# A change to a kernel

A Trainium2 kernel in raw Bass. Each change is traced through the code before it is run; then its result is given, and at the end why.

## The inputs

From the reference program:

~~~python
kernel_name = 'mk_xattn_seq_d4_seqx_r8_0faa02'
~~~

The reference program's inputs, by name, type and shape:

~~~text
x: float32 [8, 128, 256]
ctx_2048: float32 [8, 128, 256]
mask_BxS2_bf1: bool [8, 128]
mask_Bx1xSxS2_ff0: float32 [8, 1, 128, 128]
L0_xattn_w_q: float32 [256, 256]
L0_xattn_w_k: float32 [256, 256]
L0_xattn_w_v: float32 [256, 256]
L0_xattn_w_o: float32 [256, 256]
L0_xattn_alpha: float32 []
L1_xattn_ln1_w: float32 [256]
L1_xattn_ln1_b: float32 [256]
L1_xattn_q_w: float32 [256, 256]
L1_xattn_q_b: float32 [256]
L1_xattn_k_w: float32 [256, 256]
L1_xattn_k_b: float32 [256]
L1_xattn_v_w: float32 [256, 256]
L1_xattn_v_b: float32 [256]
L1_xattn_cproj_w: float32 [256, 256]
L1_xattn_cproj_b: float32 [256]
L1_xattn_ln2_w: float32 [256]
L1_xattn_ln2_b: float32 [256]
L1_xattn_fc_w: float32 [256, 1024]
L1_xattn_fc_b: float32 [1024]
L1_xattn_proj_w: float32 [1024, 256]
L1_xattn_proj_b: float32 [256]
L2_xattn_Wq: float32 [256, 256]
L2_xattn_bq: float32 [256]
L2_xattn_Wk: float32 [256, 64]
L2_xattn_bk: float32 [64]
L2_xattn_Wv: float32 [256, 64]
L2_xattn_bv: float32 [64]
L2_xattn_Wo: float32 [256, 256]
L2_xattn_bo: float32 [256]
L2_xattn_gamma: float32 [256]
L2_xattn_beta: float32 [256]
L3_xattn_ln1_scale: float32 [256]
L3_xattn_ln1_offset: float32 [256]
L3_xattn_wq1: float32 [256, 2048]
L3_xattn_bq1: float32 [2048]
L3_xattn_wk1: float32 [256, 2048]
L3_xattn_bk1: float32 [2048]
L3_xattn_wv1: float32 [256, 2048]
L3_xattn_bv1: float32 [2048]
L3_xattn_wo1: float32 [2048, 256]
L3_xattn_bo1: float32 [256]
L3_xattn_bias_k1: float32 [1, 1, 16, 128]
L3_xattn_bias_v1: float32 [1, 1, 16, 128]
L3_xattn_ln2_scale: float32 [256]
L3_xattn_ln2_offset: float32 [256]
L3_xattn_wq2: float32 [256, 2048]
L3_xattn_bq2: float32 [2048]
L3_xattn_wk2: float32 [256, 2048]
L3_xattn_bk2: float32 [2048]
L3_xattn_wv2: float32 [256, 2048]
L3_xattn_bv2: float32 [2048]
L3_xattn_wo2: float32 [2048, 256]
L3_xattn_bo2: float32 [256]
L3_xattn_bias_k2: float32 [1, 1, 16, 128]
L3_xattn_bias_v2: float32 [1, 1, 16, 128]
L3_xattn_ln_mlp_scale: float32 [256]
L3_xattn_ln_mlp_offset: float32 [256]
L3_xattn_w_fc1: float32 [256, 1024]
L3_xattn_b_fc1: float32 [1024]
L3_xattn_w_fc2: float32 [1024, 256]
L3_xattn_b_fc2: float32 [256]
~~~

## The kernel

This version passes the check below. Parts that the changes do not touch are left out, as marked.

~~~python
import concourse.bass as bass
from concourse import mybir
from contextlib import ExitStack
F32 = mybir.dt.float32
R32 = mybir.dt.float32r
U8 = mybir.dt.uint8
ALU = mybir.AluOpType
ACT = mybir.ActivationFunctionType
AX_X = mybir.AxisListType.X
P = 128
D = 256
KT = D // P
NB = 4
HALVES = 2
B = NB * HALVES
TOK = NB * P
INNER = 4 * D
MT = INNER // P
LN_EPS, LN2_EPS = 1e-5, 1e-6
BIG = 2.0 ** 127
EXPS = 3
# ... lines 22 to 54 left out
    return sum(engine in f[1] for f in fills[:n])
def products(pe, out, left, right, begin, end):
    (lh, ll), (rh, rl) = left, right
    pe.matmul(out, lh, rh, start=begin, stop=False)
    pe.matmul(out, ll, rh, start=False, stop=False)
    return pe.matmul(out, lh, rl, start=False, stop=end)
def network(nc, a, out):
    ctx = ExitStack()
    with ctx:
        def sb(name, shape, dt=F32, where=ctx):
            return where.enter_context(nc.sbuf_tensor(name, shape, dt))
        banks = [ctx.enter_context(nc.psum_tensor(f"bank{i}", [P, 512], F32)) for i in range(8)]
        Sb, Tb, Ab, Ob = banks[0:2], banks[2:4], banks[4:6], banks[6:8]
        atA, nA = place(STACK_A)
# ... lines 69 to 75 stand in the diff
        stats = sb("stats", [P, B, 6])
        mv = sb("mv", [P, B, 2])
        rstd = sb("rstd", [P, B])
        var = sb("var", [P, B])
        neg_half = sb("neg_half", [P, B])
# ... lines 81 to 96 stand in the diff
        w2 = [sb(f"w2_{n}", [P, 2, KT, D], R32, s1) for n in "qko"]
        w2v = sb("w2v", [P, 2, KT, 64], R32, s1)
        hmask1 = sb("hmask1", [P, 8], F32, s1)
# ... lines 100 to 107 stand in the diff
        s0 = ExitStack()
        stage = [sb(f"stage{i}", [P, KT, D], F32, s0) for i in range(4)]
        stage1 = [sb(f"stage1_{i}", [P, KT, D], F32, s0) for i in range(7)]
        stage_v = sb("stage_v", [P, KT, 64], F32, s0)
# ... lines 112 to 118 stand in the diff
        names0 = ["L0_xattn_w_q", "L0_xattn_w_k", "L0_xattn_w_v", "L0_xattn_w_o"]
        names1 = ["L1_xattn_q_w", "L1_xattn_k_w", "L1_xattn_v_w", "L1_xattn_cproj_w",
                  "L2_xattn_Wq", None, "L2_xattn_Wo"]
        sem = lambda n: ctx.enter_context(nc.semaphore(n))
        loaded = [sem(f"w0_loaded{i}") for i in range(4)]
        loaded1 = [sem(f"w1_loaded{i}") for i in range(7)]
        wk2_loaded, wv2_loaded = sem("wk2_loaded"), sem("wv2_loaded")
        fc_loaded, pj_loaded = sem("fc_loaded"), sem("pj_loaded")
        stacked, rows_loaded = sem("stacked"), sem("rows_loaded")
        consts, dve_step, act_step = sem("consts"), sem("dve_step"), sem("act_step")
# ... lines 129 to 133 left out
        cleared = sem("cleared")
        with nc.Block() as block:
            @block.sync
            def _(sp):
                for n in range(4):
                    sp.dma_start(stage[n][:, :, :], a[names0[n]].rearrange("(k p) n -> p k n", p=P)).then_inc(loaded[n], 16)
                for n in range(7):
                    if n == 5:
                        for k in range(KT):
                            for q in range(4):
                                sp.dma_start(stage1[5][:, k, :].rearrange("p (h g d) -> p h g d", h=8, g=4)[:, :, q, :],
                                             a["L2_xattn_Wk"][k * P:(k + 1) * P, :].rearrange("p (h d) -> p h d", d=8)
                                             ).then_inc(wk2_loaded, 16)
                        continue
                    sp.dma_start(stage1[n][:, :, :], a[names1[n]].rearrange("(k p) n -> p k n", p=P)).then_inc(loaded1[n], 16)
                sp.dma_start(stage_v[:, :, :], a["L2_xattn_Wv"].rearrange("(k p) n -> p k n", p=P)).then_inc(wv2_loaded, 16)
                sp.dma_start(stage_fc[:, :, :], a["L1_xattn_fc_w"].rearrange("(k p) n -> p k n", p=P)).then_inc(fc_loaded, 16)
                sp.dma_start(stage_pj[:, :, :], a["L1_xattn_proj_w"].rearrange("(m p) n -> p m n", p=P)).then_inc(pj_loaded, 16)
                sp.wait_ge(rows_loaded, 16 * (len(ROWS) + 2))
            @block.scalar
            def _(act):
# ... lines 155 to 178 left out
                for n in range(7):
# ... lines 180 to 185 left out
                    nc.scalar.activation((w1 + w2)[n][:, 0], stage1[n][:, :, :], ACT.Copy).then_inc(high1, 1)
                act.wait_ge(wv2_loaded, 16)
                nc.scalar.activation(w2v[:, 0], stage_v[:, :, :], ACT.Copy).then_inc(high1, 1)
                act.wait_ge(fc_loaded, 16)
                nc.scalar.activation(fcw[:, 0], stage_fc[:, :, :], ACT.Copy).then_inc(high1, 1)
                act.wait_ge(pj_loaded, 16)
                nc.scalar.activation(pjw[:, 0], stage_pj[:, :, :], ACT.Copy).then_inc(high1, 1)
# ... lines 193 to 217 stand in the diff
                dve.wait_ge(wo_high, 1)
                nc.vector.tensor_tensor(w0[3][:, 1], Ab[0][:, :].rearrange("p (k n) -> p k n", k=KT),
                                        w0[3][:, 0].bitcast(F32), ALU.subtract).then_inc(wo_low, 1)
                for n, (full, dst) in enumerate(((Sb[0], m0w), (Sb[1], v0w))):
                    dve.wait_ge(m_high, n + 1)
# ... lines 223 to 239 left out
            def _(pe):
# ... lines 241 to 262 left out
                nc.tensor.transpose(Tb[0][:, 0:nA], stackA[0:nA, :], ident[0:nA, 0:nA]).then_inc(cols_turned, 1)
                nc.tensor.transpose(Tb[1][:, 0:nB], stackB[0:nB, :], ident[0:nB, 0:nB]).then_inc(cols_turned, 1)
        cT = sb("cT", [P, 2, KT, TOK], R32, s1)
        qT = sb("qT", [P, 2, KT, TOK], R32, s1)
        kT = sb("kT", [P, 2, KT, TOK], R32, s1)
        km = sb("km", [P, 2, 2, 4, TOK], R32, s1)
# ... lines 269 to 277 stand in the diff
        s1.close()
# ... lines 279 to 289 stand in the diff
            L["G"] = L["hg"] * NB
            L["kfill"] = first(A_FILLS, f"k{n}")
            L["heads_kt"] = P // L["hd"]
        def T_free(pe, fills, n):
            if n >= 2:
                pe.wait_ge(S["T_act"], n - 1)
                if splits_in(fills, n - 1):
                    pe.wait_ge(S["T_dve"], splits_in(fills, n - 1))
# ... lines 298 to 340 left out
        def A_high(act, dst, n, bias=None):
# ... lines 342 to 348 left out
        def A_low(dve, dst, n, bias=None):
            for mt in range(KT):
# ... lines 351 to 357 left out
                i.then_inc(S["A_dve"], 1)
        def attend_pe(pe, L):
            G = L["G"]
            def scores(i):
                hg, b = divmod(i, NB)
# ... lines 363 to 382 stand in the diff
                T_free(pe, T_FILLS, n)
                pe.wait_ge(S["P_ready"], L["S"] + i + 1)
                for h in range(4):
                    last = nc.tensor.transpose(Tb[n % 2][:, h * P:(h + 1) * P], E[:, (L["S"] + i) % EXPS, h, :], ident[:, :])
                last.then_inc(S["T_full"], 1)
            def values(i):
                hg, b = divmod(i, NB)
                o_n, w = L["O"] + hg, L["hd"] + 1
                pe.wait_ge(S["T_act"], L["T"] + i + 1)
                if b == 0:
                    pe.wait_ge(S["O_read"], o_n - 1)
                bank = Ob[o_n % 2][:, 0:NB * 4 * w].rearrange("p (b h d) -> p b h d", b=NB, h=4)
# ... lines 395 to 397 left out
                last.then_inc(S["pv_done"], 1)
# ... lines 399 to 402 left out
                    turn_probs(i - 2)
                if i >= 3:
                    values(i - 3)
        def attend_act(act, L):
# ... lines 407 to 415 stand in the diff
            act.wait_ge(S["T_full"], t + 1)
# ... lines 417 to 441 stand in the diff
        def mask_high(pool, L, hg):
            if L["km"] + hg >= 2:
                pool.wait_ge(S["S_full"], km_used(L, hg))
            for h in range(4):
                kt, j = divmod(hg * 4 + h, L["heads_kt"])
                nc.gpsimd.tensor_scalar(km[:, (L["km"] + hg) % 2, 0, h, :], kT[:, 0, kt, :].bitcast(F32), L["hmask"][:, j:j + 1],
                                        1.0, ALU.mult, ALU.mult).then_inc(S["km_high"], 1)
        def attend_dve(dve, L):
            w = L["hd"] + 1
            def normalise(hg):
                o_n = L["O"] + hg
                dve.wait_ge(S["pv_done"], L["S"] + NB * (hg + 1))
                dve.wait_ge(S["O_read"], o_n)
                bank = Ob[o_n % 2][:, 0:NB * 4 * w].rearrange("p (b h d) -> p b h d", b=NB, h=4)
                nc.vector.reciprocal(r1[:, :, :], bank[:, :, :, w - 1]).then_inc(S["vstep"], 1)
                steps[0] += 1
                dve.wait_ge(S["vstep"], steps[0])
                dst = o[:, :, hg * 4 * L["hd"]:(hg + 1) * 4 * L["hd"]].rearrange("p b (h d) -> p b h d", h=4)
# ... lines 460 to 471 stand in the diff
        norms = [0]
        def norm(dve, src, dst, nb, w):
            for b in range(nb):
                nc.vector.bn_stats(stats[:, b], src(b)).then_inc(S["vstep"], 1)
            steps[0] += nb
            dve.wait_ge(S["vstep"], steps[0])
            for b in range(nb):
                nc.vector.bn_aggr(mv[:, b], stats[:, b]).then_inc(S["var_ready"], 1)
# ... lines 480 to 492 left out
            nc.gpsimd.tensor_tensor(rstd[:, 0:nb], var[:, 0:nb], neg_half[:, 0:nb], ALU.pow).then_inc(S["rstd_ready"], 1)
        psteps = [0]
        S["pool_step"] = sem("pool_step")
        def mlp_pe(pe, fills, n, o_n):
# ... lines 497 to 503 left out
            def down(m):
# ... lines 505 to 508 left out
                for b in range(NB):
                    bank = Ob[(o_n + b // 2) % 2][:, (b % 2) * D:(b % 2 + 1) * D]
# ... lines 511 to 533 left out
                nc.vector.tensor_tensor(gT[:, m % 2, 1], g[:, m % 2], gT[:, m % 2, 0].bitcast(F32), ALU.subtract).then_inc(S["g_low"], 1)
        def mlp_add(dve, o_n):
            dve.wait_ge(S["g_used"], MT)
            for f in range(2):
                nc.vector.tensor_tensor(xh[:, 2 * f:2 * f + 2], Ob[(o_n + f) % 2][:, :].rearrange("p (b d) -> p b d", b=2),
                                        xh[:, 2 * f:2 * f + 2], ALU.add).then_inc(S["O_read"], 1)
        fT = {n: first(T_FILLS, n) for n in ("c", "x", "p0", "z1", "ctx1", "z2", "x2", "ctx2")}
        fA = {n: first(A_FILLS, n) for n in ("q0", "v0", "k1", "v1", "q1", "o1", "k2", "v2", "fc", "q2", "o2")}
        with nc.Fori(0, HALVES) as half:
            with nc.Block() as block:
                @block.sync
# ... lines 545 to 552 stand in the diff
                    turn(pe, o, T_FILLS, fT["c"])
                    pe.wait_ge(S["x_loaded"], 16)
                    turn(pe, xh, T_FILLS, fT["x"])
                    pe.wait_ge(S["T_act"], 4)
                    pe.wait_ge(S["T_dve"], 4)
                    project_T(pe, m0w, aT, A_FILLS, fA["q0"])
                    project(pe, v0w, D, cT, A_FILLS, fA["v0"])
                    pe.wait_ge(S["A_act"], 2)
                    pe.wait_ge(S["A_dve"], 2)
# ... lines 562 to 571 left out
                        last = nc.tensor.transpose(Tb[fT["p0"] % 2][:, b * P:(b + 1) * P], E[:, 0, b, :], ident[:, :])
# ... lines 573 to 575 left out
                    for b in range(NB):
                        if b >= 2:
                            pe.wait_ge(S["O_read"], b - 1)
                        last = pe.matmul(Ob[b % 2][:, 0:D + 1], PT[:, 0, b, :], v0[:, b, :], start=True, stop=True)
                        last.then_inc(S["O_full" if b < NB - 1 else "pv_done"], 1)
                    pe.wait_ge(S["norm_ready"], NB)
                    turn(pe, z, T_FILLS, fT["z1"])
                    pe.wait_ge(S["T_act"], fT["z1"] + KT)
                    pe.wait_ge(S["T_dve"], splits_in(T_FILLS, fT["z1"] + KT))
# ... lines 585 to 591 stand in the diff
                    pe.wait_ge(S["T_act"], fT["ctx1"] + KT)
                    pe.wait_ge(S["T_dve"], splits_in(T_FILLS, fT["ctx1"] + KT))
                    project(pe, w1[3], D, aT, A_FILLS, fA["o1"])
                    project_T(pe, w2[1], cT, A_FILLS, fA["k2"])
                    project(pe, w2v, 64, cT, A_FILLS, fA["v2"])
                    pe.wait_ge(S["norm_ready"], 2 * NB)
                    turn(pe, z, T_FILLS, fT["z2"])
                    pe.wait_ge(S["T_act"], fT["z2"] + KT)
                    pe.wait_ge(S["T_dve"], splits_in(T_FILLS, fT["z2"] + KT))
# ... lines 601 to 607 left out
                    pe.wait_ge(S["A_dve"], read_by(A_FILLS, fA["q2"] + KT, "V"))
                    attend_pe(pe, LAYERS[2])
                    pe.wait_ge(S["O_read"], LAYERS[2]["O"] + 8)
                    turn(pe, o, T_FILLS, fT["ctx2"])
                    pe.wait_ge(S["T_act"], fT["ctx2"] + KT)
                    pe.wait_ge(S["T_dve"], splits_in(T_FILLS, fT["ctx2"] + KT))
                    project(pe, w2[2], D, aT, A_FILLS, fA["o2"])
                @block.scalar
                def _(act):
# ... lines 617 to 623 stand in the diff
                    a_free(act, "q0", 2)
                    split_high(act, aT, fT["z1"])
                    act.wait_ge(S["S_full"], 1)
                    A_high(act, qT, fA["q1"], "L1_xattn_q_b")
                    attend_act(act, LAYERS[1])
                    a_free(act, "q1", 2)
                    split_high(act, aT, fT["ctx1"])
                    act.wait_ge(S["km_high"], 16)
                    act.wait_ge(S["km_low"], 16)
# ... lines 633 to 644 left out
                def _(pool):
                    psteps[0] = 0
                    power(pool, 1, NB, LN_EPS)
                    pool.wait_ge(S["norm_ready"], NB)
                    nc.gpsimd.tensor_tensor(xh[:, :, :], xh[:, :, :], row("L1_xattn_cproj_b")[:, None, :].broadcast_to([P, NB, D]),
                                            ALU.add).then_inc(S["x_biased"], 1)
                    pool.wait_ge(S["A_act"], read_by(A_FILLS, fA["k1"] + KT, "A"))
                    for hg in range(4):
                        mask_high(pool, LAYERS[1], hg)
                    power(pool, 2, NB, LN_EPS)
                    pool.wait_ge(S["norm_ready"], 2 * NB)
                    nc.gpsimd.tensor_tensor(xh[:, :, :], xh[:, :, :], row("L1_xattn_proj_b")[:, None, :].broadcast_to([P, NB, D]),
                                            ALU.add).then_inc(S["x_biased"], 1)
                    pool.wait_ge(S["A_act"], read_by(A_FILLS, fA["k2"] + KT, "A"))
                    for hg in range(2):
                        mask_high(pool, LAYERS[2], hg)
                    pool.wait_ge(S["T_full"], fT["x2"] + KT)
                    pool.wait_ge(S["O_read"], LAYERS[2]["O"])
                    nc.gpsimd.tensor_tensor(xh[:, :, :], xh[:, :, :], row("L2_xattn_bo")[:, None, :].broadcast_to([P, NB, D]),
                                            ALU.add).then_inc(S["x_biased"], 1)
                    for hg in range(2, 8):
                        mask_high(pool, LAYERS[2], hg)
                    power(pool, 3, NB, LN2_EPS)
                @block.vector
# ... lines 669 to 679 stand in the diff
                    for f in range(2):
# ... lines 681 to 687 stand in the diff
                        dve.wait_ge(S["A_full"], n + 1)
                        nc.vector.tensor_tensor(v1[:, 2 * f:2 * f + 2, :, 0:16], Ab[n % 2][:, :].rearrange("p (b h d) -> p b h d", b=2, d=16),
                                                row("L1_xattn_v_b").rearrange("p (h d) -> p h d", d=16)[:, None].broadcast_to([P, 2, 16, 16]),
                                                ALU.add).then_inc(S["A_dve"], 1)
                    for b in range(NB):
                        if b < NB - 1:
                            dve.wait_ge(S["O_full"], b + 1)
                        else:
                            dve.wait_ge(S["pv_done"], 1)
# ... lines 697 to 699 left out
                        nc.vector.tensor_scalar(r0[:, b:b + 1], r0[:, b:b + 1], alpha[:, 0:1], None, ALU.mult).then_inc(S["vstep"], 1)
# ... lines 701 to 750 left out
                    for b in range(NB):
                        nc.vector.scalar_tensor_tensor(out=x_all[:, bass.ds(half * NB + b, 1), :], in0=z[:, b:b + 1], scalar=rstd[:, b:b + 1],
                                                       in1=row("L2_xattn_beta")[:, None, :], op0=ALU.mult, op1=ALU.add).then_inc(S["x_out"], 1)
            for each in S.values():
                nc.sync.sem_clear(each)
            nc.all_engine_barrier()
        s3 = ExitStack()
        cT3 = sb("cT3", [P, 2, KT, B * P], R32, s3)
        hT3 = sb("hT3", [P, 2, KT, B * P], R32, s3)
        t3 = ExitStack()
# ... lines 761 to 766 stand in the diff
        wo3 = sb("wo3", [P, 2, HG3, D], R32, s3)
        v_row = sb("v_row", [P, HG3 * P], F32, s3)
        bias_v_row = sb("bias_v_row", [P, HG3 * P], F32, s3)
        qT3 = sb("qT3", [P, 2, 2, B * P], R32, s3)
        kT3 = sb("kT3", [P, 2, 2, B, T3], R32, s3)
        vf = sb("vf", [P, 2, 2, HG3 * P], F32, s3)
        v3 = sb("v3", [P, 2, B, HG3 * P], R32, s3)
        E3 = sb("E3", [P, EXPS, 3, T3], F32, s3)
        PT3 = sb("PT3", [P, 2, 2, 3 * P], R32, s3)
        ctxT3 = sb("ctxT3", [P, 2, HG3, B * P], R32, s3)
        mx3 = sb("mx3", [P, EXPS, 3], F32, s3)
        nm3 = sb("nm3", [P, EXPS, 3], F32, s3)
# ... lines 779 to 831 left out
        sem = lambda n: ctx.enter_context(nc.semaphore(f"{n}3"))
# ... lines 833 to 837 left out
        def attention3(att):
            names = {n: f"L3_xattn_{n}{att + 1}" for n in ("wq", "wk", "wv", "wo", "bv", "bias_v")}
            ln_w, ln_b, bo = f"L3_xattn_ln{att + 1}_scale", f"L3_xattn_ln{att + 1}_offset", f"L3_xattn_bo{att + 1}"
            cols = colsA[:, atA["L3_xattn_bq1"]:atA["L3_xattn_bq1"] + 4 * H3] if att == 0 else colsB[:, 0:4 * H3]
            cols = cols.rearrange("p (k h) -> p k h", k=4)
            turns = ([("c", f) for f in range(4)] if att == 0 else []) + [("h", f) for f in range(4)]
# ... lines 844 to 849 stand in the diff
                def _(pe):
                    for n, (what, f) in enumerate(turns):
                        if (what, f) == ("c", 0):
                            pe.wait_ge(S["c_loaded"], 16)
                        if (what, f) == ("h", 0):
                            pe.wait_ge(S["norm_ready"], B)
                        if n >= 2:
                            pe.wait_ge(S["T_act"], n - 1)
                            pe.wait_ge(S["T_dve"], n - 1)
                        kt, half = divmod(f, 2)
                        src = c3 if what == "c" else z3
                        for b in range(NB):
                            last = nc.tensor.transpose(Tb[n % 2][:, b * P:(b + 1) * P],
                                                       src[:, half * NB + b, kt * P:(kt + 1) * P], ident[:, :])
# ... lines 864 to 869 stand in the diff
                        act.wait_ge(S["T_full"], n + 1)
                        nc.scalar.activation(dst[:, 0, kt, half * TOK:(half + 1) * TOK], Tb[n % 2][:, :], ACT.Copy).then_inc(S["T_act"], 1)
                @block.gpsimd
                def _(pool):
                    psteps[0] = 0
# ... lines 875 to 880 stand in the diff
                    norm(dve, lambda b: x_all[:, b], z3, B, row(ln_w))
                    for b in range(B):
                        nc.vector.scalar_tensor_tensor(out=z3[:, b], in0=z3[:, b], scalar=rstd[:, b:b + 1], in1=row(ln_b),
                                                       op0=ALU.mult, op1=ALU.add).then_inc(S["norm_ready"], 1)
                    for n, (what, f) in enumerate(turns):
                        kt, half = divmod(f, 2)
                        dst = cT3 if what == "c" else hT3
                        part = (kt, slice(half * TOK, (half + 1) * TOK))
                        dve.wait_ge(S["T_act"], n + 1)
                        nc.vector.tensor_tensor(dst[:, 1, part[0], part[1]], Tb[n % 2][:, :],
                                                dst[:, 0, part[0], part[1]].bitcast(F32), ALU.subtract).then_inc(S["T_dve"], 1)
# ... lines 892 to 896 left out
            with nc.Block() as block:
                @block.sync
                def _(sp):
                    def load_pair(p):
                        at = bass.ds(p * HG3 * P, HG3 * P)
                        for n, (w, t) in enumerate((("wq", wst[0]), ("wk", wst[1]), ("wv", wst[2]))):
                            reached(sp, N["w_low"], p * 3 + (n - 2))
                            sp.dma_start(t[:, :, :], a[names[w]][:, at].rearrange("(k p) n -> p k n", p=P)).then_inc(N[w + "_loaded"], 16)
                        reached(sp, N["v_low"], p * NV)
                        sp.dma_start(v_row[:, :], a[names["bv"]][at][None, :].broadcast_to([P, HG3 * P])).then_inc(N["rows_loaded"], 16)
                        sp.dma_start(bias_v_row[:, :], a[names["bias_v"]].rearrange("a b h k -> (a b h k)")[at][None, :]
                                     .broadcast_to([P, HG3 * P])).then_inc(N["rowb_loaded"], 16)
                    def load_out(p):
                        reached(sp, N["wo_low"], p * 1)
                        sp.dma_start(wo_st[:, :, :], a[names["wo"]][bass.ds(p * HG3 * P, HG3 * P), :].rearrange("(h p) n -> p h n", p=P)
                                     ).then_inc(N["wo_loaded"], 16)
                    load_pair(0)
                    load_out(0)
                    load_pair(1)
                    with sp.Fori(1, PAIRS - 1) as p:
                        load_out(p)
                        load_pair(p + 1)
                    load_out(PAIRS - 1)
                @block.gpsimd
                def _(pool):
# ... lines 922 to 949 left out
                def _(act):
                    def do(p):
                        for step in steps_of(p):
# ... lines 953 to 959 left out
                            elif what in ("q", "k"):
                                bank, n = fill3(p, step)
# ... lines 962 to 965 left out
                                if what == "q":
                                    nc.scalar.activation(qT3[:, h, 0, j * TOK:(j + 1) * TOK], Ab[bank][:, :], ACT.Identity,
                                                         bias=c).then_inc(N["A_act"], 1)
                                else:
                                    nc.scalar.activation(kT3[:, h, 0, j * NB:(j + 1) * NB, 0:P],
                                                         Ab[bank][:, :].rearrange("p (b t) -> p b t", b=NB), ACT.Identity,
                                                         bias=c).then_inc(N["A_act"], 1)
# ... lines 973 to 977 left out
                            elif what == "S":
# ... lines 979 to 982 left out
                                for b in range(GROUPS3[j][1] - GROUPS3[j][0]):
                                    last = nc.scalar.activation(E3[:, g_ % EXPS, b, 0:P + 1], Sb[g_ % 2][:, b * T3:b * T3 + P + 1], ACT.Exp,
                                                                scale=SCALE3, bias=nm3[:, g_ % EXPS, b:b + 1],
# ... lines 986 to 993 left out
                            elif what == "PV" and j >= 1:
# ... lines 995 to 998 left out
                                nc.scalar.activation(ctxT3[:, 0, h, (j - 1) * TOK:j * TOK], Ob[j - 1][:, :], ACT.Identity,
                                                     bias=const(3, p + dp, h)).then_inc(N["ctx_high"], 1)
                    passes(act, do)
                @block.vector
                def _(dve):
                    def do(p):
# ... lines 1005 to 1011 left out
                        for step in steps_of(p):
# ... lines 1013 to 1018 left out
                            elif what in ("q", "k"):
                                bank, n = fill3(p, step)
                                dve.wait_ge(N["A_act"], high3(p, step))
                                c = const(0 if what == "q" else 1, p + dp, h)
                                if what == "q":
                                    high, low, full = (qT3[:, h, 0, j * TOK:(j + 1) * TOK], qT3[:, h, 1, j * TOK:(j + 1) * TOK], Ab[bank][:, :])
                                else:
                                    high, low = kT3[:, h, 0, j * NB:(j + 1) * NB, 0:P], kT3[:, h, 1, j * NB:(j + 1) * NB, 0:P]
                                    full = Ab[bank][:, :].rearrange("p (b t) -> p b t", b=NB)
# ... lines 1028 to 1035 left out
                            elif what == "v":
                                bank, n = fill3(p, step)
# ... lines 1038 to 1043 left out
                            elif what == "S":
# ... lines 1045 to 1047 left out
                                bank = Sb[g_ % 2][:, 0:nb * T3].rearrange("p (b t) -> p b t", b=nb)[:, :, 0:P + 1]
# ... lines 1049 to 1065 left out
                            elif what == "out":
                                bank, n = fill3(p, step)
# ... lines 1068 to 1073 left out
                def _(pe):
                    def do(p):
                        for step in steps_of(p):
                            what, dp, h, j = step
                            if what in ("q", "k", "v", "out"):
                                bank, n = fill3(p, step)
# ... lines 1080 to 1135 left out
                            elif what == "out":
# ... lines 1137 to 1139 left out
                                for e in range(2):
                                    b = 2 * j + e
                                    for hh in range(HG3):
                                        last = products(pe, Ab[bank][:, e * D:(e + 1) * D], pair(ctxT3, hh, slice(b * P, (b + 1) * P)),
                                                        pair(wo3, hh), hh == 0, hh == HG3 - 1)
                                last.then_inc(N["A_full"], 1)
                    passes(pe, do)
            for each in N.values():
# ... lines 1148 to 1153 stand in the diff
                for i, name in enumerate(ROWS3):
                    act.dma_start(rows[:, i, :], a[name][None, :].broadcast_to([P, D])).then_inc(rows_in, 16)
                act.wait_ge(rows_in, 16 * len(ROWS3))
            @block.gpsimd
            def _(pool):
                nc.gpsimd.memset(kT3[:, :, :, :, P + 1:T3].bitcast(F32), 0.0)
# ... lines 1160 to 1187 stand in the diff
        with nc.Fori(0, HALVES) as half:
            with nc.Block() as block:
                @block.vector
                def _(dve):
                    steps[0] = norms[0] = 0
                    nc.vector.tensor_copy(xh[:, :, :], x_all[:, bass.ds(half * NB, NB), :]).then_inc(S["x_copied"], 1)
                    dve.wait_ge(S["x_copied"], 1)
                    norm(dve, lambda b: xh[:, b], z, NB, row("L3_xattn_ln_mlp_scale"))
                    for b in range(NB):
                        nc.vector.scalar_tensor_tensor(out=z[:, b], in0=z[:, b], scalar=rstd[:, b:b + 1], in1=row("L3_xattn_ln_mlp_offset"),
                                                       op0=ALU.mult, op1=ALU.add).then_inc(S["norm_ready"], 1)
                    split_low(dve, aT, 0)
                    mlp_dve(dve)
                    dve.wait_ge(S["x_biased"], 1)
                    mlp_add(dve, 0)
                @block.gpsimd
                def _(pool):
                    psteps[0] = 0
                    power(pool, 1, NB, LN_EPS)
                    pool.wait_ge(S["norm_ready"], NB)
                    nc.gpsimd.tensor_tensor(xh[:, :, :], xh[:, :, :], row("L3_xattn_b_fc2")[:, None, :].broadcast_to([P, NB, D]),
                                            ALU.add).then_inc(S["x_biased"], 1)
                @block.scalar
                def _(act):
                    split_high(act, aT, 0)
                    mlp_act(act, MLP_A, 0, ACT.Gelu, "L3_xattn_b_fc1")
                @block.tensor
                def _(pe):
                    pe.wait_ge(S["norm_ready"], NB)
                    turn(pe, z, MLP_T, 0)
                    pe.wait_ge(S["T_act"], KT)
                    pe.wait_ge(S["T_dve"], KT)
                    mlp_pe(pe, MLP_A, 0, 0)
                @block.sync
                def _(sp):
                    sp.wait_ge(S["O_read"], 2)
                    sp.dma_start(out[bass.ds(half * NB, NB)].rearrange("b t d -> t b d"), xh[:, :, :]).then_inc(S["stored"], 16)
                    sp.wait_ge(S["stored"], 16)
# ... lines 1226 to 1244 left out
~~~

## The check

Each version is built for the chip and then run in the instruction-level simulator with its race detector on. The run must end, and the outputs must be finite and agree with the reference within bounds. A version can fail by a data race, a semaphore race, a deadlock, NaN or inf, wrong values, a read of memory that it has not written, or a refusal by the build. The simulator fills memory that was never written with NaN and refuses most reads of bytes that still belong to an earlier tile.

## Change 1, to the kernel above

~~~diff
--- before.py
+++ after.py
@@ -69,7 +69,6 @@
         atB, nB = place(STACK_B)
         x_all = sb("x_all", [P, B, D])
         ident = sb("ident", [P, P])
-        identR = sb("identR", [P, P], R32)
         colsA = sb("colsA", [P, nA])
         colsB = sb("colsB", [P, nB])
         rows = sb("rows", [P, len(ROWS), D])
@@ -81,16 +80,17 @@
         def mlp_memory(where, tag):
             return (sb("xh" + tag, [P, NB, D], F32, where), sb("z" + tag, [P, NB, D], F32, where),
                     sb("aT" + tag, [P, 2, KT, TOK], R32, where), sb("g" + tag, [P, 2, TOK], F32, where),
-                    sb("gT" + tag, [P, 2, 2, TOK], R32, where), sb("fcw" + tag, [P, 2, KT, INNER], R32, where),
-                    sb("pjw" + tag, [P, 2, MT, D], R32, where))
+                    sb("gT" + tag, [P, 2, 2, TOK], R32, where))
         def row(name):
             return rows[:, (ROWS if name in ROWS else ROWS3).index(name), :]
         def col(name, i):
             return colsA[:, atA[name] + i:atA[name] + i + 1]
         def pair(t, *idx):
             return t[(slice(None), 0) + idx], t[(slice(None), 1) + idx]
+        fcw = sb("fcw", [P, 2, KT, INNER], R32)
+        pjw = sb("pjw", [P, 2, MT, D], R32)
         s1 = ExitStack()
-        xh, z, aT, g, gT, fcw, pjw = mlp_memory(s1, "_half")
+        xh, z, aT, g, gT = mlp_memory(s1, "_half")
         m0w = sb("m0w", [P, 2, KT, D], R32, s1)
         v0w = sb("v0w", [P, 2, KT, D], R32, s1)
         w1 = [sb(f"w1_{n}", [P, 2, KT, D], R32, s1) for n in "qkvo"]
@@ -100,8 +100,6 @@
         hmask2 = sb("hmask2", [P, 16], F32, s1)
         bv2 = sb("bv2", [P, 64], F32, s1)
         alpha = sb("alpha", [P, 1], F32, s1)
-        one_row = sb("one_row", [P, P], R32, s1)
-        key_mask = sb("key_mask", [P, TOK], R32, s1)
         v0 = sb("v0", [P, NB, D + 1], F32, s1)
         v1 = sb("v1", [P, NB, 16, 17], F32, s1)
         v2 = sb("v2", [P, NB, 8, 9], F32, s1)
@@ -112,7 +110,6 @@
         w0 = [sb(f"w0_{n}", [P, 2, KT, D], R32, s0) for n in "qkvo"]
         stackA = sb("stackA", [P, P], F32, s0)
         stackB = sb("stackB", [P, P], F32, s0)
-        ones = sb("ones", [P, P], F32, s0)
         stage_fc = sb("stage_fc", [P, KT, INNER], F32, s0)
         stage_pj = sb("stage_pj", [P, MT, D], F32, s0)
         s0.close()
@@ -193,25 +190,18 @@
             @block.gpsimd
             def _(pool):
                 nc.gpsimd.memset(ident[:, :], 0.0).then_inc(cleared, 1)
-                nc.gpsimd.memset(ones[:, :], 0.0).then_inc(cleared, 1)
                 nc.gpsimd.memset(neg_half[:, :], -0.5)
                 pool.wait_ge(cleared, 1)
                 nc.gpsimd.affine_select(out=ident[:, :], in_=ident[:, :], compare_op=ALU.not_equal, fill=1.0,
                                         base=0, pattern=[[-1, P]], channel_multiplier=1).then_inc(consts, 1)
-                pool.wait_ge(cleared, 2)
-                nc.gpsimd.memset(ones[0:1, :], 1.0).then_inc(consts, 1)
                 nc.gpsimd.memset(v0[:, :, D:D + 1], 1.0)
                 nc.gpsimd.memset(v1[:, :, :, 16:17], 1.0)
                 nc.gpsimd.memset(v2[:, :, :, 8:9], 1.0)
             @block.vector
             def _(dve):
                 dve.wait_ge(consts, 1)
-                nc.vector.tensor_copy(identR[:, :], ident[:, :])
                 nc.vector.tensor_reduce(hmask1[:, :], ident[:, :].rearrange("p (h d) -> p h d", d=16), AX_X, ALU.add)
                 nc.vector.tensor_reduce(hmask2[:, :], ident[:, :].rearrange("p (h d) -> p h d", d=8), AX_X, ALU.add)
-                dve.wait_ge(consts, 2)
-                nc.vector.tensor_copy(one_row[:, :], ones[:, :])
-                nc.vector.memset(key_mask[:, :].bitcast(F32), 0.0)
                 for n in range(3):
                     dve.wait_ge(high0, n + 1)
                     nc.vector.tensor_tensor(w0[n][:, 1], stage[n][:, :, :], w0[n][:, 0].bitcast(F32), ALU.subtract).then_inc(low0, 1)
@@ -269,9 +259,9 @@
         E = sb("E", [P, EXPS, 4, P], F32, s1)
         PT = sb("PT", [P, 2, 4, P], F32, s1)
         o = sb("o", [P, NB, D], F32, s1)
-        mask2f = g[:, 0, :].rearrange("p (b t) -> p b t", b=NB)
-        mask2 = sb("mask2", [P, 2, NB, P], R32, s1)
-        mask1b = sb("mask1b", [1, TOK], U8, s1)
+        mask1b = sb("mask1b", [P, NB, P], U8, s1)
+        masks = {1: sb("mask1", [P, NB, P], F32, s1), 2: sb("mask2", [P, NB, P], F32, s1)}
+        nm = sb("nm", [P, EXPS, 4], F32, s1)
         mx = sb("mx", [P, EXPS, 4], F32, s1)
         r0 = sb("r0", [P, NB], F32, s1)
         r1 = sb("r1", [P, NB, 4], F32, s1)
@@ -279,11 +269,11 @@
         sem = lambda n: ctx.enter_context(nc.semaphore(n))
         S = {n: sem(n) for n in (
             "c_loaded", "x_loaded", "mask1_loaded", "mask2_loaded", "T_full", "A_full", "S_full", "O_full",
-            "T_act", "T_dve", "A_act", "A_dve", "S_sub", "O_read", "P_ready", "pv_done",
-            "km_high", "km_low", "norm_ready", "var_ready", "rstd_ready", "x_biased", "g_ready", "g_high",
-            "g_low", "g_used", "masks_ready", "vstep", "x_out")}
-        LAYERS = {1: dict(hd=16, hg=4, scale=0.25, v=v1, hmask=hmask1, kbias="L1_xattn_k_b"),
-                  2: dict(hd=8, hg=8, scale=1.0, v=v2, hmask=hmask2, kbias="L2_xattn_bk")}
+            "T_act", "T_dve", "A_act", "A_dve", "S_read", "nm_ready", "O_read", "P_ready", "pv_done",
+            "km_high", "km_low", "norm_ready", "var_ready", "rstd_ready", "x_biased", "g_high",
+            "g_low", "g_used", "mask1_ready", "vstep", "x_out")}
+        LAYERS = {1: dict(hd=16, hg=4, scale=0.25, v=v1, mask=masks[1], hmask=hmask1, kbias="L1_xattn_k_b"),
+                  2: dict(hd=8, hg=8, scale=1.0, v=v2, mask=masks[2], hmask=hmask2, kbias="L2_xattn_bk")}
         for n, L in LAYERS.items():
             L["S"], L["T"], L["O"] = first(S_FILLS, f"s{n}"), first(T_FILLS, f"p{n}"), first(O_FILLS, f"pv{n}")
             L["km"] = 0 if n == 1 else 4
@@ -363,20 +353,14 @@
                 n = L["S"] + i
                 kt = hg * 4 // L["heads_kt"]
                 if n >= 2:
-                    pe.wait_ge(S["S_sub"], n - 1)
+                    pe.wait_ge(S["S_read"], n - 1)
                 if b == 0:
                     pe.wait_ge(S["km_high"], 4 * (L["km"] + hg + 1))
                     pe.wait_ge(S["km_low"], 4 * (L["km"] + hg + 1))
                 bank = Sb[n % 2][:, :].rearrange("p (h t) -> p h t", h=4)
                 buf = (L["km"] + hg) % 2
-                products(pe, bank, pair(qT, kt, slice(b * P, (b + 1) * P)),
-                         (km[:, buf, 0, :, b * P:(b + 1) * P], km[:, buf, 1, :, b * P:(b + 1) * P]), True, False)
-                if L["hd"] == 16:
-                    m = key_mask[:, None, b * P:(b + 1) * P].broadcast_to([P, 4, P])
-                    last = pe.matmul(bank, one_row[:, :], m, start=False, stop=True)
-                else:
-                    pe.matmul(bank, identR[:, :], mask2[:, 0, b, None, :].broadcast_to([P, 4, P]), start=False, stop=False)
-                    last = pe.matmul(bank, identR[:, :], mask2[:, 1, b, None, :].broadcast_to([P, 4, P]), start=False, stop=True)
+                last = products(pe, bank, pair(qT, kt, slice(b * P, (b + 1) * P)),
+                                (km[:, buf, 0, :, b * P:(b + 1) * P], km[:, buf, 1, :, b * P:(b + 1) * P]), True, True)
                 last.then_inc(S["S_full"], 1)
             def turn_probs(i):
                 n = L["T"] + i
@@ -407,9 +391,11 @@
             G = L["G"]
             for i in range(G + 2):
                 if i < G:
-                    act.wait_ge(S["S_sub"], L["S"] + i + 1)
-                    e = E[:, (L["S"] + i) % EXPS]
-                    nc.scalar.activation(e, e, ACT.Exp, scale=L["scale"]).then_inc(S["P_ready"], 1)
+                    act.wait_ge(S["nm_ready"], L["S"] + i)
+                    e, m = E[:, (L["S"] + i) % EXPS], nm[:, (L["S"] + i) % EXPS]
+                    for h in range(4):
+                        last = nc.scalar.activation(e[:, h], e[:, h], ACT.Exp, scale=L["scale"], bias=m[:, h:h + 1])
+                    last.then_inc(S["P_ready"], 1)
                 if i >= 2:
                     evict_probs(act, L["S"] + i - 2, L["T"] + i - 2)
         def evict_probs(act, s, t):
@@ -417,25 +403,26 @@
             if s >= 2:
                 act.wait_ge(S["pv_done"], s - 1)
             nc.scalar.activation(PT[:, s % 2], Tb[t % 2][:, :].rearrange("p (h t) -> p h t", h=4), ACT.Copy).then_inc(S["T_act"], 1)
-        def soften(dve, s, t):
+        def soften(dve, s, L, b):
             bank = Sb[s % 2][:, :].rearrange("p (h t) -> p h t", h=4)
             dve.wait_ge(S["S_full"], s + 1)
-            nc.vector.tensor_reduce(mx[:, s % EXPS], bank, AX_X, ALU.max).then_inc(S["vstep"], 1)
+            if s >= EXPS:
+                dve.wait_ge(S["T_full"], T_of_S[s - EXPS] + 1)
+            nc.vector.tensor_tensor(E[:, s % EXPS], bank, L["mask"][:, b, None, :].broadcast_to([P, 4, P]),
+                                    ALU.add).then_inc(S["S_read"], 1)
+            dve.wait_ge(S["S_read"], s + 1)
+            nc.vector.tensor_reduce(mx[:, s % EXPS], E[:, s % EXPS], AX_X, ALU.max).then_inc(S["vstep"], 1)
             steps[0] += 1
             dve.wait_ge(S["vstep"], steps[0])
-            if s >= EXPS:
-                dve.wait_ge(S["T_full"], T_of_S[s - EXPS] + 1)
-            nc.vector.tensor_tensor(E[:, s % EXPS], bank, mx[:, s % EXPS, :, None].broadcast_to([P, 4, P]),
-                                    ALU.subtract).then_inc(S["S_sub"], 1)
+            nc.vector.tensor_scalar(nm[:, s % EXPS], mx[:, s % EXPS], -L["scale"], None, ALU.mult).then_inc(S["nm_ready"], 1)
         T_of_S = [first(T_FILLS, "p0")] + [first(T_FILLS, "p1") + i for i in range(16)] + [first(T_FILLS, "p2") + i for i in range(32)]
         steps = [0]
-        def mask_low(dve, L, hg):
-            if L["km"] + hg >= 2:
+        def mask_low(dve, L, hg, h):
+            if h == 0 and L["km"] + hg >= 2:
                 dve.wait_ge(S["S_full"], km_used(L, hg))
-            for h in range(4):
-                kt, j = divmod(hg * 4 + h, L["heads_kt"])
-                nc.vector.tensor_scalar(km[:, (L["km"] + hg) % 2, 1, h, :], kT[:, 1, kt, :].bitcast(F32), L["hmask"][:, j:j + 1],
-                                        None, ALU.mult).then_inc(S["km_low"], 1)
+            kt, j = divmod(hg * 4 + h, L["heads_kt"])
+            nc.vector.tensor_scalar(km[:, (L["km"] + hg) % 2, 1, h, :], kT[:, 1, kt, :].bitcast(F32), L["hmask"][:, j:j + 1],
+                                    None, ALU.mult).then_inc(S["km_low"], 1)
         def km_used(L, hg):
             n = L["km"] + hg - 2
             return 1 + NB * (n + 1)
@@ -460,12 +447,17 @@
                 nc.vector.tensor_tensor(dst, bank[:, :, :, 0:w - 1], r1[:, :, :, None].broadcast_to([P, NB, 4, w - 1]),
                                         ALU.mult).then_inc(S["O_read"], 1)
             dve.wait_ge(S["A_dve"], read_by(A_FILLS, L["kfill"] + KT, "V"))
-            mask_low(dve, L, 0)
+            for h in range(4):
+                mask_low(dve, L, 0, h)
+            if L["hd"] == 16:
+                dve.wait_ge(S["mask1_ready"], 1)
+            else:
+                dve.wait_ge(S["mask2_loaded"], 16)
             for i in range(L["G"]):
                 hg, b = divmod(i, NB)
-                if b == 0 and hg + 1 < L["hg"]:
-                    mask_low(dve, L, hg + 1)
-                soften(dve, L["S"] + i, L["T"] + i)
+                if hg + 1 < L["hg"]:
+                    mask_low(dve, L, hg + 1, b)
+                soften(dve, L["S"] + i, L, b)
                 if b == NB - 1 and hg >= 1:
                     normalise(hg - 1)
             normalise(L["hg"] - 1)
@@ -545,8 +537,8 @@
                 def _(sp):
                     sp.dma_start(o[:, :, :], a["ctx_2048"][bass.ds(half * NB, NB)].rearrange("b t d -> t b d")).then_inc(S["c_loaded"], 16)
                     sp.dma_start(xh[:, :, :], a["x"][bass.ds(half * NB, NB)].rearrange("b t d -> t b d")).then_inc(S["x_loaded"], 16)
-                    sp.dma_start(mask1b[:, :], a["mask_BxS2_bf1"][bass.ds(half * NB, NB)].rearrange("b t -> (b t)")[None, :]).then_inc(S["mask1_loaded"], 16)
-                    sp.dma_start(mask2f[:, :, :], a["mask_Bx1xSxS2_ff0"][bass.ds(half * NB, NB)].rearrange("b o q t -> q (b o) t")).then_inc(S["mask2_loaded"], 16)
+                    sp.dma_start(mask1b[:, :, :], a["mask_BxS2_bf1"][bass.ds(half * NB, NB)][None].broadcast_to([P, NB, P])).then_inc(S["mask1_loaded"], 16)
+                    sp.dma_start(masks[2][:, :, :], a["mask_Bx1xSxS2_ff0"][bass.ds(half * NB, NB)].rearrange("b o q t -> q (b o) t")).then_inc(S["mask2_loaded"], 16)
                 @block.tensor
                 def _(pe):
                     pe.wait_ge(S["c_loaded"], 16)
@@ -585,7 +577,6 @@
                     project_T(pe, w1[0], aT, A_FILLS, fA["q1"])
                     pe.wait_ge(S["A_act"], read_by(A_FILLS, fA["q1"] + KT, "A"))
                     pe.wait_ge(S["A_dve"], read_by(A_FILLS, fA["q1"] + KT, "V"))
-                    pe.wait_ge(S["masks_ready"], 3)
                     attend_pe(pe, LAYERS[1])
                     pe.wait_ge(S["O_read"], LAYERS[1]["O"] + 4)
                     turn(pe, o, T_FILLS, fT["ctx1"])
@@ -617,7 +608,7 @@
                     split_high(act, cT, fT["c"])
                     split_high(act, aT, fT["x"])
                     A_high(act, qT, fA["q0"])
-                    act.wait_ge(S["S_sub"], 1)
+                    act.wait_ge(S["S_read"], 1)
                     nc.scalar.activation(E[:, 0], E[:, 0], ACT.Exp, scale=D ** -0.5).then_inc(S["P_ready"], 1)
                     A_high(act, kT, fA["k1"], "L1_xattn_k_b")
                     evict_probs(act, 0, fT["p0"])
@@ -669,11 +660,7 @@
                 def _(dve):
                     steps[0] = norms[0] = 0
                     dve.wait_ge(S["mask1_loaded"], 16)
-                    nc.vector.tensor_scalar(key_mask[0:1, :], mask1b[:, :], 1.0, BIG, ALU.subtract, ALU.mult).then_inc(S["masks_ready"], 1)
-                    dve.wait_ge(S["mask2_loaded"], 16)
-                    nc.vector.tensor_copy(mask2[:, 0], mask2f[:, :, :]).then_inc(S["masks_ready"], 1)
-                    dve.wait_ge(S["masks_ready"], 2)
-                    nc.vector.tensor_tensor(mask2[:, 1], mask2f[:, :, :], mask2[:, 0].bitcast(F32), ALU.subtract).then_inc(S["masks_ready"], 1)
+                    nc.vector.tensor_scalar(masks[1][:, :, :], mask1b[:, :, :], 1.0, BIG, ALU.subtract, ALU.mult).then_inc(S["mask1_ready"], 1)
                     split_low(dve, cT, fT["c"])
                     split_low(dve, aT, fT["x"])
                     A_low(dve, qT, fA["q0"])
@@ -681,7 +668,12 @@
                         n = fA["v0"] + f
                         dve.wait_ge(S["A_full"], n + 1)
                         nc.vector.tensor_copy(v0[:, 2 * f:2 * f + 2, 0:D], Ab[n % 2][:, :].rearrange("p (b d) -> p b d", b=2)).then_inc(S["A_dve"], 1)
-                    soften(dve, 0, fT["p0"])
+                    bank = Sb[0][:, :].rearrange("p (b t) -> p b t", b=NB)
+                    dve.wait_ge(S["S_full"], 1)
+                    nc.vector.tensor_reduce(mx[:, 0], bank, AX_X, ALU.max).then_inc(S["vstep"], 1)
+                    steps[0] += 1
+                    dve.wait_ge(S["vstep"], steps[0])
+                    nc.vector.tensor_tensor(E[:, 0], bank, mx[:, 0, :, None].broadcast_to([P, NB, P]), ALU.subtract).then_inc(S["S_read"], 1)
                     A_low(dve, kT, fA["k1"], "L1_xattn_k_b")
                     for f in range(2):
                         n = fA["v1"] + f
@@ -761,6 +753,8 @@
         c3 = sb("c3", [P, B, D], F32, t3)
         z3 = sb("z3", [P, B, D], F32, t3)
         t3.close()
+        fc_st = sb("fc_st", [P, KT, INNER], F32, s3)
+        pj_st = sb("pj_st", [P, MT, D], F32, s3)
         wst = [sb(f"wst_{n}", [P, KT, HG3 * P], F32, s3) for n in "qkv"]
         wo_st = sb("wo_st", [P, HG3, D], F32, s3)
         w3 = [sb(f"w3_{n}", [P, 2, KT, HG3 * P], R32, s3) for n in "qkv"]
@@ -844,6 +838,9 @@
             with nc.Block() as block:
                 @block.sync
                 def _(sp):
+                    if att == 1:
+                        sp.dma_start(fc_st[:, :, :], a["L3_xattn_w_fc1"].rearrange("(k p) n -> p k n", p=P)).then_inc(fc_in, 16)
+                        sp.dma_start(pj_st[:, :, :], a["L3_xattn_w_fc2"].rearrange("(m p) n -> p m n", p=P)).then_inc(pj_in, 16)
                     if att == 0:
                         sp.dma_start(c3[:, :, :], a["ctx_2048"].rearrange("b t d -> t b d")).then_inc(S["c_loaded"], 16)
                 @block.tensor
@@ -864,6 +861,11 @@
                         last.then_inc(S["T_full"], 1)
                 @block.scalar
                 def _(act):
+                    if att == 1:
+                        act.wait_ge(fc_in, 16)
+                        nc.scalar.activation(fcw[:, 0], fc_st[:, :, :], ACT.Copy).then_inc(split3, 1)
+                        act.wait_ge(pj_in, 16)
+                        nc.scalar.activation(pjw[:, 0], pj_st[:, :, :], ACT.Copy).then_inc(split3, 1)
                     for n, (what, f) in enumerate(turns):
                         kt, half = divmod(f, 2)
                         dst = cT3 if what == "c" else hT3
@@ -875,6 +877,10 @@
                     power(pool, 1, B, LN_EPS)
                     pool.wait_ge(S["norm_ready"], B)
                     nc.gpsimd.tensor_tensor(x_all[:, :, :], x_all[:, :, :], row(bo)[:, None, :].broadcast_to([P, B, D]), ALU.add)
+                    if att == 1:
+                        for n, (full, split) in enumerate(((fc_st, fcw), (pj_st, pjw))):
+                            pool.wait_ge(split3, n + 1)
+                            nc.gpsimd.tensor_tensor(split[:, 1], full[:, :, :], split[:, 0].bitcast(F32), ALU.subtract)
                 @block.vector
                 def _(dve):
                     steps[0] = norms[0] = 0
@@ -1148,6 +1154,7 @@
                 nc.sync.sem_clear(each)
             nc.all_engine_barrier()
         rows_in = ctx.enter_context(nc.semaphore("rows_in"))
+        fc_in, pj_in, split3 = (ctx.enter_context(nc.semaphore(n)) for n in ("fc_in", "pj_in", "split3"))
         with nc.Block() as block:
             @block.scalar
             def _(act):
@@ -1160,28 +1167,8 @@
         attention3(0)
         attention3(1)
         s4 = ExitStack()
-        xh, z, aT, g, gT, fcw, pjw = mlp_memory(s4, "_last")
-        fc_st = sb("fc_st", [P, KT, INNER], F32, s4)
-        pj_st = sb("pj_st", [P, MT, D], F32, s4)
+        xh, z, aT, g, gT = mlp_memory(s4, "_last")
         s4.close()
-        sem = lambda n: ctx.enter_context(nc.semaphore(n))
-        fc_in, pj_in, split3 = sem("fc_in"), sem("pj_in"), sem("split3")
-        with nc.Block() as block:
-            @block.sync
-            def _(sp):
-                sp.dma_start(fc_st[:, :, :], a["L3_xattn_w_fc1"].rearrange("(k p) n -> p k n", p=P)).then_inc(fc_in, 16)
-                sp.dma_start(pj_st[:, :, :], a["L3_xattn_w_fc2"].rearrange("(m p) n -> p m n", p=P)).then_inc(pj_in, 16)
-            @block.scalar
-            def _(act):
-                act.wait_ge(fc_in, 16)
-                nc.scalar.activation(fcw[:, 0], fc_st[:, :, :], ACT.Copy).then_inc(split3, 1)
-                act.wait_ge(pj_in, 16)
-                nc.scalar.activation(pjw[:, 0], pj_st[:, :, :], ACT.Copy).then_inc(split3, 1)
-            @block.vector
-            def _(dve):
-                for n, (s, d) in enumerate(((fc_st, fcw), (pj_st, pjw))):
-                    dve.wait_ge(split3, n + 1)
-                    nc.vector.tensor_tensor(d[:, 1], s[:, :, :], d[:, 0].bitcast(F32), ALU.subtract)
         S["x_copied"], S["stored"] = sem("x_copied"), sem("stored")
         used = [S[n] for n in ("T_full", "T_act", "T_dve", "A_full", "A_act", "A_dve", "O_read", "g_high", "g_low", "g_used", "vstep",
                                "var_ready", "rstd_ready", "norm_ready", "pool_step", "x_biased", "x_copied", "stored")]
~~~

### Trace

1. Hunks in order.
 - `identR`, `one_row`, `key_mask` and `ones` go, with their set-up instructions and the `cleared` 2 and `consts` 2 waits.
 - `fcw` and `pjw` move from `mlp_memory` to the outer stack.
 - `mask2f` in `g` and the split `mask2` become `masks[1]`, `masks[2]`; `mask1b` spans 128 partitions; `nm` is new.
 - Semaphores `S_sub`, `masks_ready`, `g_ready` go; `S_read`, `nm_ready`, `mask1_ready` come.
 - `scores` drops its mask matmuls. `attend_act` runs four Exp instructions with a bias.
 - `soften` adds the mask into `E`, reduces, and scales into `nm`. `mask_low` takes one head per call.
 - Mask DMAs, the layer 0 softmax and waits are rewritten.
 - `fc_st` and `pj_st` are allocated after `t3.close()`, and their load and split move into the first block of `attention3(1)`. The separate block goes, with its `sem` lambda.

2. Removed constants. Do waits remain on increments that are gone? `consts` now reaches 1 in the printed gpsimd block and DVE waits for 1; `cleared` reaches 1 and Pool waits for 1. Lines left out might wait on `consts`, which cannot be seen. Printed users of `identR` and `one_row` were only in `scores`, which dropped them.

3. Mask loads. `mask1b` is [128, 4, 128] U8, and its source `[None].broadcast_to([P, NB, P])` has that shape; a DMA source may repeat. DVE waits `mask1_loaded` 16, writes `masks[1]` and increments `mask1_ready`; `attend_dve` waits for it at 1. `masks[2]` is filled by DMA and waited on by `mask2_loaded` 16. Values are 0 or -2^127, as before, now added in fp32 by DVE. A fully masked row gives max -2^127, `nm` = 2^125, and 0.25·(-2^127) + 2^125 = 0, so Exp gives 1, finite.

4. `soften` counts. Layer 0 increments `S_read` to 1. For s = 1: `S_full` 2, add into `E[:, 1]`, `S_read` 2, wait 2, reduce, `vstep`, wait, `nm_ready` 1. ACT at i = 0 waits `nm_ready` ≥ 1. At s = 17, the first of layer 2, sixteen increments precede it and ACT waits 17. The last, s = 48, gives 48, and ACT waits 17 + 31 = 48. The counts agree; `nm_ready` skips s = 0 on both sides.

5. Reuse of `E`, `nm` and `mx`. At s = 4, slot 1, DVE waits `T_full` of s = 1. That transpose waited `P_ready`, hence the four Exp instructions of s = 1, which waited `nm_ready`. So the old `nm` and `E` reads are over. The increment is only on the last Exp; the ScalarE queue is strict FIFO by the Trainium skill's PSUM page, and only that instruction's update marks the group.

6. PSUM. Score n overwrites bank n % 2 after `S_read` ≥ n - 1, which soften n - 2 supplies with its only read of the bank. In layer 0 the reduce is waited on through `vstep` before the subtract increments `S_read`. `products(..., True, True)` starts and stops its own group. The add has one PSUM input and one SBUF input, both starting at partition 0, which is legal.

7. `mask_low` by heads: can PE and DVE block each other? In layer 1, at i = 0..3 DVE writes heads 0..3 of hg 1; `km_low` is 8 before soften i = 3. PE at score 4 waits `km_low` 8 and `S_read` 4, having already issued turn 1, which soften i = 4 needs. Middle trip: at i = 4 the head 0 write waits `S_full` 5, met by score 3, whose `S_full` does not depend on it. Last trip: hg + 1 < hg count is false in the final group. No cycle.

8. Names: `fc_in`, `pj_in`, `split3` are created before `attention3(0)` is called. `sem` now stays the one with suffix 3, giving `x_copied3` and `stored3`. `g_ready` has no printed user, and the cleared list of the MLP omits it.

9. Space. Phase 1 shrinks by a few KiB. Phase 3 gains 32 KiB of `fcw`/`pjw` and up to 16 KiB of staging; `HG3`, `T3` and the length of `ROWS` are left out, so the total cannot be formed.

10. Whose bytes are `fc_st` and `pj_st`? The stacks are closed while handles are still used, as with `s0.close()` before the staging DMAs, so a later allocation takes the released bytes. Here:
 - `c3 = sb("c3", [P, B, D], F32, t3)` is 8·256·4 = 8192 bytes per partition.
 - `z3` likewise is 8192 bytes, right after it.
 - `t3.close()` releases both.
 - `fc_st` is 2·1024·4 = 8192 bytes and lands on `c3`.
 - `pj_st` is 8·256·4 = 8192 bytes and lands on `z3`.
 Previously the released bytes went to `wst`, `wo_st` and the start of `w3`, which serve the second block of `attention3`, after the first block ended.

11. Is `c3` dead when `fc_st` is loaded? `turns` has "c" entries only for `att == 0`, and its load is only there too. The `fc_st` load is under `att == 1`. That half is clear.

12. Is `z3` dead? No. With `att == 1`, DVE runs `norm(dve, lambda b: x_all[:, b], z3, B, row(ln_w))` and then `scalar_tensor_tensor(out=z3[:, b], in0=z3[:, b], ...)`. PE transposes `src[:, half * NB + b, ...]` with `src` being `z3` for every turn. In the same block sync issues `sp.dma_start(pj_st[:, :, :], ...)` with no wait before it. ACT reads `pj_st` after `pj_in` 16, and Pool reads it after `split3` 2.

13. Does any wait order the DMA against these? `pj_in` is waited on only by ACT. DVE's norm chain waits on `vstep`, `rstd_ready` and the like, never on `pj_in`. PE waits `norm_ready`, and `T_act`/`T_dve`. ACT does run its splits before its transposes' copies, but DVE's writes of `z3` and PE's first transposes precede or run beside them. DVE writes and the DMA's writes to the same 8192 bytes are unordered on every schedule. Either the projection weights or the normalised rows would be destroyed; the unordered accesses are met first.

14. Rest of that block. `pjw[:, 1]` is written by Pool without an increment and read only after later block ends. `fcw` is last used by the layer 1 MLP in the earlier loop.

15. Weighing. The softmax rewrite holds by its counts. The certain fault is `pj_st` on top of live `z3` in the first block of `attention3(1)`, with nothing between the load and DVE's writes. Space exhaustion is a smaller, unformable possibility, and wrong values would only follow the race. The forecast is a data race.

Verdict before the run: it fails with a data race (chance of passing: 5 in 100).

### Result

The version failed with a data race.

~~~text
RaceCondition: Single-core race (core 0)
WRITE(z3) without proper synchronization with prior op WRITE(pj_st) that updates pj_in to 16, but this WRITE only waited on pj_in >= 0. The prior op is SDMA packets on HWDGE queue of SP (qSPDynamicHW) engines 0,1,2,3,4,5,6,7,8,9,10,11,12,13,14,15 (#79 on engine 0).
Prior Instruction I-5360 :  SP DMACopy out=[dt.float32@pj_st_set:[[2048, 128], [256, 8], [1, 256]]] in=[dt.float32@in_L3_xattn_w_fc2_dram_set:[[256, 128], [32768, 8], [1, 256]]] queue=qSPDynamicHW mode=Copy oob_is_err=True cce_op=AluOpType.bypass single_packet=False ant_dge_precooked=True  update:S[pj_in]+=16
Current Instruction I-5430 : DVE TensorScalarPtr wait:S[var_ready]>=8 out=[dt.float32@z3_set:[[2048, 128], [1, 256]]] in=[dt.float32@x_all_set:[[2048, 128], [1, 256]], dt.float32@mv_set:[[16, 128], [1, 1]], dt.float32@rows_set+768:[[2560, 128], [1, 256]]] op0=AluOpType.subtract reverse0=False op1=AluOpType.mult reverse1=False apply_transpose=False is_tensor_scalar_addr=False is_scalar_tensor_tensor=True is_tensor_tensor_scan=False negate_second_output=False  update:S[vstep]++1
~~~

## Trying a fix

Steps 10, 12 and 13 found this: DVE's write of `z3` (I-5430, waiting only for `var_ready` 8) meets the SP load of `pj_st` (I-5360), unordered by `pj_in`. `pj_st` needs bytes outside `t3`; `fc_st` may keep those of `c3`, as step 11 shows.

~~~diff
--- before.py
+++ after.py
@@ -750,4 +750,5 @@
         cT3 = sb("cT3", [P, 2, KT, B * P], R32, s3)
         hT3 = sb("hT3", [P, 2, KT, B * P], R32, s3)
+        pj_st = sb("pj_st", [P, MT, D], F32, s3)
         t3 = ExitStack()
         c3 = sb("c3", [P, B, D], F32, t3)
@@ -755,5 +756,4 @@
         t3.close()
         fc_st = sb("fc_st", [P, KT, INNER], F32, s3)
-        pj_st = sb("pj_st", [P, MT, D], F32, s3)
         wst = [sb(f"wst_{n}", [P, KT, HG3 * P], F32, s3) for n in "qkv"]
         wo_st = sb("wo_st", [P, HG3, D], F32, s3)
~~~

`pj_st` now precedes `c3` and `z3`, so `t3.close()` never releases its bytes. `fc_st` still takes the 8192 bytes of `c3`, and `z3` is again covered by `wst` and the tensors after it, used in the second block. The tensors of `s3` are the same, so their total is unchanged. A second fault in the softmax or the last MLP could still show, but the counts in the trace hold, and a pass is likely. Chance of passing: 88 in 100.

The patched version passed the check.

The run confirms that the `z3` conflict is gone and that no second fault shows in the simulator; the patched version was not run on a chip. The patch cures the fault by placement: it adds no wait and gives up no part of the change. "waiting only for `var_ready` 8" holds for the instruction's own wait; DVE had also passed the `vstep` wait in `norm`. Which tensors lie on `z3` depends on `HG3`, which is left out, and that they are first used in the second block rests partly on left-out lines.

## Why change 1 failed

Two writes of the same bytes need an order between them, for instance by a wait or by the end of a block; the message applies that rule, and the Trainium skill's overview calls unsynced concurrent access to the same memory a real hazard. Before the change the load stood in a block of its own after both `attention3` calls, when `z3` was finished. A chip would likely be harmed, in normalised rows or MLP weights (not run).

The trace in hindsight. The forecast was right, and by the real cause. Two remarks beside the cause are loose. In step 1, `masks[1]` takes the place of `key_mask`, not of `mask2f` or `mask2`. In step 3, the values 0 or -2^127 follow from the code only for `masks[1]`, with a mask of 0 and 1; `masks[2]` is loaded from the input as it stands.

Recounted: layer 2 ends at `nm_ready` 17 + 31 = 48, and score 4 of layer 1 waits `S_read` 4 and `km_low` 8.

Step 10's remark that the released bytes formerly reached the start of `w3` rests on `HG3`, which is left out. The doubt about space in step 9 is settled for the build: the failing version was built and run. The patched version keeps the softmax rewrite and passed, so the counts and orders that steps 4 to 7 conclude for it stood the check.

To carry over. When a load is moved earlier, and its staging buffer is allocated after a stack is closed, add up the bytes to see which closed buffers it covers. Check that each earlier use of those buffers is ordered before the load, and each later use after the last read of the staged data.
